# A change to a kernel

A Trainium2 kernel in Tile. Each change is traced through the code before it is run; then its result is given, and at the end why.

## The reference

~~~python
import numpy as np
import jax
import jax.numpy as jnp
def _softmax(x, axis=-1):
    return jax.nn.softmax(x, axis=axis)
def _gelu(x):
    return jax.nn.gelu(x, approximate=True)
def _silu(x):
    return jax.nn.silu(x)
def _sigmoid(x):
    return jax.nn.sigmoid(x)
def _layernorm(x, axis=-1, eps=1e-5):
    m = jnp.mean(x, axis=axis, keepdims=True)
    v = jnp.var(x, axis=axis, keepdims=True)
    return (x - m) / jnp.sqrt(v + eps)
def _scatter_add(tgt, idx, src, axis=0):
    return tgt.at[idx].add(src)
def _segment_sum(src, seg, n):
    return jax.ops.segment_sum(src, seg, n)
kernel_name = 'mk_adj_preln_d1_adj_1024_03d2e8'
def setup_inputs(seed: int = 0):
    np.random.seed(seed)
    _w = jnp.asarray
    def _rec_inputs():
        import jax
        import jax.numpy as jnp
        _gk = jax.random.key(seed)
        x = 7.22e-05 + 1 * jax.random.normal(jax.random.fold_in(_gk, 1), (3327, 1024), jnp.float32)
        _a = jax.random.bernoulli(jax.random.fold_in(_gk, 2), 0.00240457, (3327, 3327))
        _a = jnp.logical_or(_a, jnp.swapaxes(_a, -1, -2))
        _a = jnp.logical_or(_a, jnp.eye(3327, dtype=bool))
        adj = _a.astype(jnp.int32)
        return x, adj
    x, adj = _rec_inputs()
    def _L0_gnn_setup():
        import jax, jax.numpy as jnp
        import numpy as np
        N, D, O = (8192, 1024, 1024)
        key = jax.random.key(seed)
        ks = jax.random.split(key, 6)
        s = 1.0 / np.sqrt(D)
        x = jax.random.normal(ks[0], (N, D), dtype=jnp.float32)
        adj = jax.random.randint(ks[1], (N, N), 0, 2, dtype=jnp.int32)
        Wf = jax.random.normal(ks[2], (D, D), dtype=jnp.float32) * s
        Wg = jax.random.normal(ks[3], (D, D), dtype=jnp.float32) * s
        W = jax.random.normal(ks[4], (D, O), dtype=jnp.float32) * s
        bf = jnp.zeros((D,), dtype=jnp.float32)
        bg = jnp.zeros((D,), dtype=jnp.float32)
        bW = jnp.zeros((O,), dtype=jnp.float32)
        return {'x': x, 'adj': adj, 'Wf': Wf, 'bf': bf, 'Wg': Wg, 'bg': bg, 'W': W, 'bW': bW}
    _L0_gnn_all = _L0_gnn_setup()
    _L0_gnn_in = {k: v for k, v in _L0_gnn_all.items() if k in ('Wf', 'bf', 'Wg', 'bg', 'W', 'bW', )}
    del _L0_gnn_all
    return {
        "x": x,
        "adj": adj,
        "L0_gnn_Wf": _L0_gnn_in["Wf"],
        "L0_gnn_bf": _L0_gnn_in["bf"],
        "L0_gnn_Wg": _L0_gnn_in["Wg"],
        "L0_gnn_bg": _L0_gnn_in["bg"],
        "L0_gnn_W": _L0_gnn_in["W"],
        "L0_gnn_bW": _L0_gnn_in["bW"],
    }
def reference(x, adj, L0_gnn_Wf, L0_gnn_bf, L0_gnn_Wg, L0_gnn_bg, L0_gnn_W, L0_gnn_bW):
    import jax
    import jax.numpy as jnp
    def _L0_gnn_ref(x, adj, Wf, bf, Wg, bg, W, bW):
        import jax, jax.numpy as jnp
        import numpy as np
        N, D, O = (8192, 1024, 1024)
        NEG = jnp.float32(-9000000000000000.0)
        f = x @ Wf + bf
        g = x @ Wg + bg
        e = jax.nn.relu(f @ g.T)
        scores = jnp.where(adj > 0, e, NEG)
        attention = jax.nn.softmax(scores, axis=1)
        x_W = x @ W + bW
        return attention @ x_W
    h = jnp.maximum(_layernorm(x, axis=-1), 0.0)
    x = x + _L0_gnn_ref(h, adj, L0_gnn_Wf, L0_gnn_bf, L0_gnn_Wg, L0_gnn_bg, L0_gnn_W, L0_gnn_bW)
    return x
~~~

## The kernel

This version passes the check below. Parts that the changes do not touch are left out, as marked.

~~~python
from contextlib import ExitStack, contextmanager
import concourse.bass as bass
import concourse.tile as tile
from concourse import mybir
from concourse.masks import make_identity, make_lower_triangular, make_upper_triangular
from concourse._compat import with_exitstack
FP = mybir.dt.float32
I32 = mybir.dt.int32
AF = mybir.ActivationFunctionType
ALU = mybir.AluOpType
AX = mybir.AxisListType
PSUM = bass.MemoryType.PSUM
# ... lines 13 to 15 left out
EPS = 1e-5
BF = mybir.dt.bfloat16
SEG = 16
KM = 40
KL = 24
MORE = 2
NBIN = 48
CAPS = [37, 25, 23, 22, 21, 21, 20, 20, 19, 19, 18, 18, 17, 17, 17, 16, 16, 15, 15, 15, 14, 14, 13, 13, 12, 11]
ORDER = [24, 15, *range(15), *range(16, 24), 25]
# ... lines 25 to 28 left out
LAG = 2
# ... lines 30 to 42 left out
):
    nc = tc.nc
    N, D = x.shape
    O = W.shape[1]
    P = 128
    CB = 512
    KD = D // P
    NT = (N + P - 1) // P
    NB = (N + CB - 1) // CB
    TPB = CB // P
    OH = O // CB
# ... lines 54 to 58 left out
    const = ctx.enter_context(tc.tile_pool(name="const", bufs=1))
    big = ctx.enter_context(tc.tile_pool(name="big", bufs=1))
    dram = ctx.enter_context(tc.tile_pool(name="dram", bufs=1, space=DRAM))
    ident = const.tile([P, P], FP, name="ident")
    make_identity(nc, ident)
    eps = const.tile([P, 1], FP, name="eps")
# ... lines 65 to 70 left out
    with tc.tile_pool(name="weights", bufs=2) as wpool:
# ... lines 72 to 76 left out
        with tc.tile_pool(name="ln", bufs=3) as ln, tc.tile_pool(name="lnc", bufs=1) as lnc, tc.tile_pool(
            name="p_tr", bufs=3, space=PSUM
        ) as p_tr, tc.tile_pool(name="p_xw", bufs=4, space=PSUM) as p_xw:
            bW_sb = lnc.tile([P, O], FP, name="bW_sb")
            def normed_T(t):
                n = rows(t)
                xt = ln.tile([P, D], FP, name="xt")
                nc.sync.dma_start(xt[:n], x[t * P : t * P + n, :])
                st = ln.tile([P, D // CB, 6], FP, name="st")
# ... lines 86 to 121 left out
            W_sb = load_weight(W, "W_sb")
# ... lines 123 to 131 left out
        with tc.tile_pool(name="stage", bufs=2) as stage, tc.tile_pool(
# ... lines 133 to 165 left out
    small = ctx.enter_context(tc.tile_pool(name="small", bufs=4))
    p_s = ctx.enter_context(tc.tile_pool(name="p_s", bufs=2, space=PSUM))
    p_t = ctx.enter_context(tc.tile_pool(name="p_t", bufs=2, space=PSUM))
    p_o = ctx.enter_context(tc.tile_pool(name="p_o", bufs=1, space=PSUM))
# ... lines 170 to 256 left out
def edge_path(ctx: ExitStack, tc: tile.TileContext, x, adj, Wf, bf, Wg, bg, W, bW, out, flag):
    nc = tc.nc
    N, D = x.shape
    O = W.shape[1]
    P = 128
    CB = 512
    KD = D // P
    QB = 342
    QW = 3 * QB
    NT = (N + P - 1) // P
    OH = O // CB
    SW = -(-N // SEG)
    PW = KL + 1
# ... lines 270 to 275 left out
    const = ctx.enter_context(tc.tile_pool(name="const", bufs=1))
    wts = ctx.enter_context(tc.tile_pool(name="wts", bufs=1))
    wgpool = ctx.enter_context(tc.tile_pool(name="wg", bufs=1))
    dram = ctx.enter_context(tc.tile_pool(name="dram", bufs=1, space=DRAM))
    hd = dram.tile([N, D], FP, name="hd")
    pd = dram.tile([N, PW], I32, name="pd")
    cd = dram.tile([N, SEG * 8], FP, name="cd")
    ident = const.tile([P, P], FP, name="ident")
    make_identity(nc, ident)
    iotak = const.tile([P, KM], FP, name="iotak")
    nc.gpsimd.iota(iotak, pattern=[[1, KM]], base=0, channel_multiplier=0, allow_small_or_imprecise_dtypes=True)
    bads = const.tile([P, 3], FP, name="bads")
    nc.gpsimd.memset(bads, 0.0)
    perm = const.tile([P, NT], I32, name="perm")
    final = const.tile([P, 1], I32, name="final")
    A_sb = wts.tile([P, KD, QW], FP, name="A_sb")
    vb = wts.tile([P, QW], FP, name="vb")
    qpool = ctx.enter_context(tc.tile_pool(name="q", bufs=2))
    def gather(to, table, idx, **kw):
        return nc.gpsimd.indirect_dma_start(
            out=to,
            out_offset=None,
            in_=table,
            in_offset=bass.IndirectOffsetOnAxis(ap=idx, axis=0),
            **kw,
        )
    with ExitStack() as part1:
        pool1 = lambda name, bufs, **kw: part1.enter_context(tc.tile_pool(name=name, bufs=bufs, **kw))
        ln = pool1("ln", 6)
        wT = pool1("wT", 2)
        c1 = pool1("c1", 1)
        lnj = pool1("lnj", 1)
        cpool = pool1("cand", 2)
        candp = pool1("candp", 4)
        kpool = pool1("key", 5)
        p_tr = pool1("p_tr", 2, space=PSUM)
        p_mm = pool1("p_mm", 4, space=PSUM)
        p_c = pool1("p_c", 1, space=PSUM)
        HW = SEG // 2 * SW
# ... lines 315 to 329 stand in the diff
        bgT = c1.tile([P, KD], FP, name="bgT")
        rs, xs, stats, cands = {}, {}, {}, {}
        def load_adj(t, parts=((0, N),)):
            n = rows(t)
            r = rs[t] = kpool.tile([P, N], FP, name="r")
            for c0, c1_ in parts:
                for b, m in pieces(t):
                    nc.sync.dma_start(r.bitcast(I32)[b : b + m, c0:c1_], adj[t * P + b : t * P + b + m, c0:c1_])
        def load_x(t):
            xt = xs[t] = ln.tile([P, D], FP, name="xt")
            for b, m in pieces(t):
                nc.sync.dma_start(xt[b : b + m], x[t * P + b : t * P + b + m, :])
        def load_w(w, c):
            nc.sync.dma_start(A_sb[:, c, :D], w[c * P : (c + 1) * P, :])
        def degrees(t, parts=((0, N),)):
            n, r = rows(t), rs[t]
            a = r.bitcast(I32)
            for i, (b, e) in enumerate(parts):
                to = deg[:n, t : t + 1] if not i else half[:n]
                nc.scalar.activation(r[:n, b:e], a[:n, b:e], AF.Sign, accum_out=to)
                if i:
                    nc.scalar.activation(deg[:n, t : t + 1], deg[:n, t : t + 1], AF.Identity, bias=half[:n])
        def keys(t, eng):
            n, r = rows(t), rs[t]
            for b, e in HALVES:
                eng.tensor_mul(r[:n, b:e], r[:n, b:e], iotaj[:n, b:e])
        def measured(t, on_vector):
            n, xt = rows(t), xs[t]
            stats[t] = ln.tile([P, 1], FP, name="nmr"), ln.tile([P, 1], FP, name="rstd")
            if on_vector:
                st = lnj.tile([P, D // CB, 6], FP, name="st")
                for c in range(D // CB):
                    nc.vector.bn_stats(st[:n, c, :], xt[:n, c * CB : (c + 1) * CB])
                xs[t, 0] = mv = ln.tile([P, 2], FP, name="mv")
                nc.vector.bn_aggr(mv[:n], st[:n])
        def rooted(t):
            n, xt = rows(t), xs[t]
            nmr, rstd = stats[t]
            if (t, 0) in xs:
                mv = xs[t, 0]
                nc.scalar.activation(nmr[:n], mv[:n, 0:1], AF.Copy, scale=-1.0)
                nc.scalar.activation(rstd[:n], mv[:n, 1:2], AF.Sqrt, bias=eps[:n])
            else:
                sums = lnj.tile([P, 2], FP, name="sums")
                j = lnj.tile([P, D], BF, name="lnj")
                nc.scalar.activation(j[:n], xt[:n], AF.Copy, accum_out=sums[:n, 0:1])
                nc.scalar.activation(nmr[:n], sums[:n, 0:1], AF.Copy, scale=-1.0 / D)
                j = lnj.tile([P, D], BF, name="lnj")
                nc.scalar.activation(j[:n], xt[:n], AF.Square, bias=nmr[:n], accum_out=sums[:n, 1:2])
                nc.scalar.activation(rstd[:n], sums[:n, 1:2], AF.Sqrt, bias=eps[:n], scale=1.0 / D)
        def inverted(t):
            rstd = stats[t][1]
            nc.vector.reciprocal(rstd[: rows(t)], rstd[: rows(t)])
        def scaled(t):
            n, xt = rows(t), xs[t]
            nmr, rstd = stats[t]
            nc.scalar.activation(nmr[:n], nmr[:n], AF.Copy, scale=rstd[:n])
            nc.scalar.activation(xt[:n], xt[:n], AF.Relu, bias=nmr[:n], scale=rstd[:n])
        def store_h(t):
            for b, m in pieces(t):
                nc.sync.dma_start(hd[t * P + b : t * P + b + m, :], xs[t][b : b + m])
        def store_left(t):
            for b, m in pieces(t):
                nc.sync.dma_start(cd[t * P + b : t * P + b + m, :], cands[t][b : b + m])
        def store_lists(t0, t1):
            full = min(t1, N // P)
            if full > t0:
                nc.sync.dma_start(
                    pd[t0 * P : full * P, :].rearrange("(t p) k -> p t k", p=P), pay[:, t0:full, :]
                )
            if t1 > full:
                for b, m in pieces(full):
                    nc.sync.dma_start(pd[full * P + b : full * P + b + m, :], pay[b : b + m, full, :])
        def segments(t, s0, s1):
            n, r = rows(t), rs[t]
            if not s0:
                cands[t] = candp.tile([P, SEG * 8], FP, name="cand")
            for s in range(s0, s1):
                nc.vector.max(cands[t][:n, s * 8 : s * 8 + 8], r[:n, s * SW : min(N, (s + 1) * SW)])
        def listed(t):
            n, cand = rows(t), cands[t]
            u = t % BATCH if t < NT - 2 else 0
            lst = held[:, NBIN + u * KL : NBIN + (u + 1) * KL]
            nc.vector.tensor_scalar(
                pos[:n], cand[:n], 0.0, None, op0=ALU.is_gt, op1=ALU.add, accum_out=cnt[:n, t : t + 1]
            )
            for i in range(0, KL, 8):
                nc.vector.max(lst[:n, i : i + 8], cand[:n])
                if i + 8 < KL:
                    nc.vector.match_replace(cand[:n], lst[:n, i : i + 8], cand[:n], 0.0)
            if t >= NT - 2 or u == BATCH - 1:
                nc.vector.tensor_scalar(
                    pay[:n, t - u : t + 1, :KL],
                    held[:n, NBIN : NBIN + (u + 1) * KL].rearrange("p (t k) -> p t k", k=KL),
                    1.0, -1.0, op0=ALU.max, op1=ALU.add,
                )
        def one_hot(t0, t1):
            n = rows(t0)
            nc.vector.tensor_tensor(
                oh[:n, t0:t1, :],
                iotad[:n, None, :].to_broadcast([n, t1 - t0, NBIN]),
                deg[:n, t0:t1, None].to_broadcast([n, t1 - t0, NBIN]),
                op=ALU.is_equal,
            )
        def before(t):
            nc.tensor.matmul(pre, tri, oh[:, t, :], start=(t == 0), stop=False, skip_group_check=True)
        def after(t):
            nc.tensor.matmul(pre, low, oh[:, t, :], start=False, stop=(t == NT - 1), skip_group_check=True)
        def placed(t):
            n = rows(t)
            hit = cpool.tile([P, NBIN], FP, name="hit")
            nc.vector.scalar_tensor_tensor(
                hit[:n], pre[:n], 1.0, oh[:n, t, :], op0=ALU.mult, op1=ALU.mult, accum_out=rp[:n, t : t + 1]
            )
        emptied1 = []
        def empty():
            while emptied1:
                emptied1.pop(0)()
        def transposed(to, wr):
            for g in range(0, KD, 4):
                ps = p_tr.tile([P, 4, P], FP, name="ps_tr")
                for k in range(4):
                    nc.tensor.transpose(ps[:, k, :], wr[:, (g + k) * P : (g + k + 1) * P], ident)
                emptied1.append(lambda g=g, ps=ps: nc.scalar.copy(to[:, g : g + 4, :], ps))
        WfTs = {}
        def factor(c):
            WfTs[c] = wT.tile([P, KD, P], FP, name="WfT")
            transposed(WfTs[c], A_sb[:, c, :D])
        def factor_b():
            WfTs[KD] = wT.tile([P, KD, P], FP, name="WfT")
            nc.scalar.copy(WfTs[KD], bfT[:, :, None].to_broadcast([P, KD, P]))
        def product(c, o):
            ps = p_mm.tile([P, CB], FP, name="ps_A")
            for k in range(KD):
                nc.tensor.matmul(
                    ps[:, :QB], WfTs[c][:, k, :], WgT[:, k, o : o + QB], start=(k == 0), stop=(k == KD - 1)
                )
            to = A_sb[:, c, o : o + QB] if c < KD else vb[:, o : o + QB]
            emptied1.append(lambda: nc.scalar.copy(to, ps[:, :QB]))
        steps = []
        for c in [KD, *range(KD)]:
            nxt = 0 if c == KD else c + 1
            steps.append((product, c, 0))
            if nxt < KD:
                steps.append((factor, nxt))
            steps += [(product, c, QB), (product, c, 2 * QB)]
        S0, S1 = 4, 22
        plan = {i: [] for i in range(NT)}
# ... lines 478 to 491 stand in the diff
            load_adj(2)
            load_w(Wg, 2)
            load_w(Wg, 3)
            load_adj(3)
            load_adj(4)
            for c in range(4, KD):
                load_w(Wg, c)
            degrees(0, HALVES)
# ... lines 500 to 544 stand in the diff
                        empty()
# ... lines 546 to 551 stand in the diff
                for t in of(at_scale, i):
                    scaled(t)
                segments(i, SEG // 2, SEG)
                if i + 5 < NT:
                    load_adj(i + 5)
# ... lines 557 to 585 stand in the diff
                    store_lists(i - BATCH, i)
# ... lines 587 to 624 stand in the diff
            above = work[:, : NT * NBIN].rearrange("p (t d) -> p t d", d=NBIN)
            wide = work.bitcast(BF)[:, 2 * NT * NBIN :]
            ohs, place, slots = (
                wide[:, o * NT * NT : (o + w) * NT * NT] for o, w in ((0, 1), (1, 2), (3, 1))
            )
            ohs = ohs.rearrange("p (t s) -> p t s", s=NT)
            place = place.rearrange("p (t a s) -> p t a s", a=2, s=NT)
            slots = slots.rearrange("p (t s) -> p t s", s=NT)
            ohp = kpool.tile([P, N], FP, name="r").bitcast(BF)[:, : NT * P].rearrange("p (t d) -> p t d", d=P)
            incl = c1.tile([P, NBIN], FP, name="incl")
# ... lines 635 to 640 stand in the diff
            nc.vector.tensor_add(ranki, rank, rp)
            lo = c1.tile([P, NT], I32, name="lo")
# ... lines 643 to 654 stand in the diff
            nc.vector.tensor_tensor(
# ... lines 656 to 699 stand in the diff
            segments(last, 0, SEG)
            listed(last)
            store_lists(last, NT)
            store_left(last)
            over = c1.tile([P, 1], FP, name="over")
            nc.vector.tensor_scalar(over, part, float(rows(NT - 1)), float(N), op0=ALU.is_ge, op1=ALU.mult)
            nc.vector.tensor_tensor(final, perm[:, NT - 1 : NT], over, op=ALU.add)
            ne = c1.tile([P, NT], FP, name="ne")
            nc.vector.tensor_tensor(ne, deg, cnt, op=ALU.not_equal)
            nc.vector.tensor_reduce(bads[:, 0:1], ne, AX.X, ALU.max)
            nc.vector.tensor_scalar(ne, deg, 1.0, None, op0=ALU.is_lt)
            nc.vector.tensor_reduce(bads[:, 1:2], ne, AX.X, ALU.max)
            nc.vector.tensor_tensor(slots, ohs, caps[:, None, :].to_broadcast([P, NT, NT]), op=ALU.mult)
            has = c1.tile([P, NT], FP, name="has")
            nc.vector.tensor_reduce(has, slots, AX.X, ALU.add)
            nc.vector.scalar_tensor_tensor(ne, has, 1.0, deg, op0=ALU.max, op1=ALU.is_lt)
            nc.vector.tensor_reduce(bads[:, 2:3], ne, AX.X, ALU.max)
    bWb = ctx.enter_context(tc.tile_pool(name="bW", bufs=1, reuse_waits="tile")).tile([P, O], FP, name="bWb")
    nc.sync.dma_start(bWb, bW[None, :].to_broadcast([P, O]))
    psp = ctx.enter_context(tc.tile_pool(name="ps", bufs=3, reuse_waits="tile"))
    gpool = ctx.enter_context(tc.tile_pool(name="G", bufs=26, reuse_waits="tile"))
    mpool = ctx.enter_context(tc.tile_pool(name="more", bufs=1, reuse_waits="tile"))
    hTpool = ctx.enter_context(tc.tile_pool(name="hT", bufs=1, reuse_waits="tile"))
# ... lines 723 to 725 left out
    small = ctx.enter_context(tc.tile_pool(name="small", bufs=2, reuse_waits="tile"))
    p_q = ctx.enter_context(tc.tile_pool(name="p_q", bufs=2, space=PSUM, reuse_waits="tile"))
    p_t = ctx.enter_context(tc.tile_pool(name="p_t", bufs=2, space=PSUM, reuse_waits="tile"))
    p_y = ctx.enter_context(tc.tile_pool(name="p_y", bufs=1, space=PSUM, reuse_waits="tile"))
    p_o = ctx.enter_context(tc.tile_pool(name="p_o", bufs=2, space=PSUM, reuse_waits="tile"))
    def transposed2(to, of):
        for g in range(0, KD, 4):
            ps = p_t.tile([P, 4, P], FP, name="ps_t")
            for k in range(4):
                ins = nc.tensor.transpose(ps[:, k, :], of[:, (g + k) * P : (g + k + 1) * P], ident)
            copied = nc.scalar.copy(to[:, g : g + 4, :], ps)
        return copied, ins
    st = {}
    queue = {}
    @contextmanager
    def in_line():
        with ExitStack() as both:
            for ins in queue.values():
                both.enter_context(tc.issue_after(ins.ins))
            yield
    banks = {}
    def filled(pool, name, row, w, at, fresh=False):
        ps = pool.tile([P, CB], FP, name=name)
        if fresh:
            nc.tensor.matmul(ps, ident, A_sb[:, 0, :CB], start=True, stop=True)
        o = at * w % row.shape[1]
        banks[name, at] = ps
        return nc.scalar.copy(ps[:, :w], row[:, o : o + w])
# ... lines 754 to 760 stand in the diff
        fetch_list(s)
        fetch_rows(s)
    def fetch_list(s):
        pi = st[s]["pi"] = psp.tile([P, PW], I32, name="pi")
        gather(pi, pd[:, :], perm[:, s : s + 1])
    def fetch_rows(s):
        hp = st.setdefault(s, {})["hp"] = gpool.tile([P, D], FP, name="G")
        return gather(hp, hd[:, :], perm[:, s : s + 1])
    def prepare(s):
        e = st[s]
        pi = e["pi"]
        hT = hTpool.tile([P, KD, P], FP, name="hT")
        with in_line():
            copied, ins = transposed2(hT, e["hp"])
        if queue:
            queue["act"], queue["pe"] = copied, ins
        e["q"] = qpool.tile([P, QW], FP, name="q")
        e["ps_q"] = []
        for i, o in enumerate(range(0, QW, QB)):
            at = 3 * ORDER.index(s) + i
            ps = banks.pop(("ps_q", at))
            e["ps_q"].append(ps)
            with in_line():
                for k in range(KD):
                    ins = nc.tensor.matmul(
                        ps[:, :QB], hT[:, k, :], A_sb[:, k, o : o + QB], start=False, stop=(k == KD - 1),
                        skip_group_check=True,
                    )
            if queue:
                queue["pe"] = ins
            if not i:
                emptied(s, i)
        if not queue:
            prepared(s)
    def emptied(s, i):
        e = st[s]
        at = 3 * ORDER.index(s) + i
        with in_line():
            ins = nc.scalar.copy(e["q"][:, i * QB : (i + 1) * QB], e["ps_q"][i][:, :QB])
            if at + 2 < 3 * NT:
                ins = filled(p_q, "ps_q", vb, QB, at + 2)
        if queue:
            queue["act"] = ins
    def prepared(s):
        emptied(s, 1)
        emptied(s, 2)
        listed(s)
    def listed(s):
        e = st[s]
        pi = e["pi"]
        df = pi.bitcast(FP)[:, KL : KL + 1]
        mask = e["mask"] = small.tile([P, KM], FP, name="mask")
        nc.vector.tensor_scalar(mask, iotak, df, NEG, op0=ALU.is_ge, op1=ALU.mult)
        e["sc"] = small.tile([P, KM], FP, name="sc")
        if s == NT - 1:
            e["x"] = gpool.tile([P, O], FP, name="G")
            gather(e["x"], x[:, :], perm[:, s : s + 1])
        e["edges"] = [pi[:, k : k + 1] for k in range(KL)]
        if s >= MORE:
            return
        ct = xpool.tile([P, O], FP, name="res")[:, : SEG * 8]
        with tc.issue_after(st["gathered"].ins):
            gather(ct, cd[:, :], perm[:, s : s + 1])
        found = mpool.tile([P, KM - KL + 8], FP, name="found")
        for i in range(0, KM - KL + 8, 8):
            nc.vector.max(found[:, i : i + 8], ct)
            if i < KM - KL:
                nc.vector.match_replace(ct, found[:, i : i + 8], ct, 0.0)
        more = mpool.tile([P, KM - KL], I32, name="more")
        nc.vector.tensor_scalar(more, found[:, 8:], 1.0, -1.0, op0=ALU.max, op1=ALU.add)
        e["edges"] += [more[:, k : k + 1] for k in range(KM - KL)]
    G = {}
# ... lines 833 to 839 stand in the diff
                junk, g, e["q"][:, :D], 1.0, e["q"][:, D : D + 1], op0=ALU.mult, op1=ALU.add,
                accum_out=e["sc"][:, k : k + 1],
            )
    def softmax(s, k0, k1, last):
        e = st[s]
        sc = e["sc"][:, k0:k1]
        nc.vector.scalar_tensor_tensor(sc, sc, 0.0, e["mask"][:, k0:k1], op0=ALU.max, op1=ALU.add)
        nm = small.tile([P, 1], FP, name="nm")
        nc.vector.tensor_reduce(nm, sc, AX.X, ALU.max, negate=True)
        if k0:
            nc.vector.tensor_tensor(nm, nm, e["nm"], op=ALU.min)
        l = small.tile([P, 1], FP, name="l")
        with in_line():
            nc.scalar.activation(sc, sc, AF.Exp, bias=nm, accum_out=l)
        if k0:
            al = small.tile([P, 1], FP, name="al")
            nc.scalar.activation(al, e["nm"], AF.Exp, bias=nm, scale=-1.0)
            nc.vector.scalar_tensor_tensor(l, e["l"], al, l, op0=ALU.mult, op1=ALU.add)
        if last:
            rs = small.tile([P, 1], FP, name="rs")
# ... lines 860 to 866 left out
    def on_tensor(s, k0, k1):
        m = min(max(0, CAPS[s] - (7 if s in ORDER[-2:] else 12)), k1 - k0 - 2) if s not in ORDER[:2] else (k1 - k0) // 2
        ks = range(max(k0, 1), k1)
        return [k for i, k in enumerate(ks) if (i + 1) * m // len(ks) > i * m // len(ks)]
    def sum_transposed(e, g, first, last):
        if first:
            e["yT"] = p_y.tile([P, KD, P], FP, name="yT_ps")
        for c in range(KD):
            ins = nc.tensor.matmul(
                e["yT"][:, c, :], g[:, c * P : (c + 1) * P], ident, is_transpose=True,
# ... lines 877 to 897 left out
    def project(s):
# ... lines 899 to 905 left out
        for o in range(OH):
            ps = banks.pop(("ps_o", OH * ORDER.index(s) + o))
            with in_line():
                for k in range(KD):
                    ins = nc.tensor.matmul(
# ... lines 911 to 915 left out
    def result(s):
        e = st[s]
        r = e["r"] = xpool.tile([P, O], FP, name="res")
        for o in range(OH):
# ... lines 920 to 923 left out
            at = OH * ORDER.index(s) + o + 2
            with in_line():
                ins = nc.scalar.copy(to, ps)
                if at < OH * NT:
                    ins = filled(p_o, "ps_o", bWb, CB, at)
            queue["act"] = ins
        if s < NT - 1:
            gather(r, x[:, :], perm[:, s : s + 1], compute_op=ALU.add)
    def finish(s):
        with tc.issue_after(st["gathered"].ins):
            ins = nc.gpsimd.indirect_dma_start(
                out=out[:, :],
                out_offset=bass.IndirectOffsetOnAxis(ap=perm[:, s : s + 1] if s < N // P else final, axis=0),
                in_=st[s]["r"],
# ... lines 938 to 941 left out
        tc.declare_no_dep(ins.ins, group="results", reason="other rows")
        tc.add_to_no_dep_group("results", ins.ins)
    def failed():
        worst = small.tile([P, 1], FP, name="bad")
        nc.vector.tensor_reduce(worst, bads, AX.X, ALU.max)
        onesf = small.tile([P, 1], FP, name="onesf")
        nc.vector.memset(onesf, 1.0)
        ps = p_t.tile([P, 4, P], FP, name="ps_t")[:, 0, :]
        nc.tensor.matmul(ps[0:1, 0:1], worst, onesf, start=True, stop=True)
        nc.vector.tensor_copy(flag[0:1, 0:1], ps[0:1, 0:1])
        return nc.values_load(flag[0:1, 0:1], min_val=0, max_val=1 << 20)
    units = []
    for s in ORDER:
        cap = CAPS[s]
        first = FIRST if cap - FIRST <= LARGEST else (cap + 1) // 2
        units += [(s, 0, first), (s, first, cap)] if cap > ONE_CHUNK else [(s, 0, cap)]
    done = set()
    def dots(s, ks):
        for k in ks:
# ... lines 961 to 972 stand in the diff
        at = ORDER.index(s)
        if at and last and at + 2 < NT:
# ... lines 975 to 981 stand in the diff
            s2, a, b = units[i + 1]
            dots(s2, range(a, min(b, a + AHEAD)))
        if done_with and last:
            finish(done_with.pop())
        combine(s, k0, k1, last)
        if rest:
            rest()
            rest = None
        if last:
            if at:
                result(ORDER[at - 1])
                done_with.append(ORDER[at - 1])
            if at + 2 < NT:
                prepare(ORDER[at + 2])
            def rest(s=s, at=at):
                if at + 2 < NT:
                    prepared(ORDER[at + 2])
                project(s)
            if not at or i + 1 == len(units) or units[i + 1][2] == CAPS[units[i + 1][0]]:
                rest()
                rest = None
            if at + 2 == NT - 1:
                bad = failed()
    finish(done_with.pop())
    result(ORDER[-1])
    finish(ORDER[-1])
    return bad
def kernel_body(tc: tile.TileContext, x, adj, Wf, bf, Wg, bg, W, bW, out):
    nc = tc.nc
    with tc.tile_pool(name="flag", bufs=1) as fpool:
        flag = fpool.tile([1, 1], I32, name="flag")
        bad = edge_path(tc, x, adj, Wf, bf, Wg, bg, W, bW, out, flag)
        with tc.If(bad > 0):
            dense_path(tc, x, adj, Wf, bf, Wg, bg, W, bW, out)
# ... lines 1016 to 1018 left out
def kernel(**inputs):
# ... lines 1020 to 1026 left out
    for name in _INS:
        a = _np.ascontiguousarray(inputs[name])
        arrays[f"in_{name}_dram"] = a
        args.append(nc.dram_tensor(f"in_{name}_dram", a.shape, _mybir.dt.from_np(a.dtype), kind="ExternalInput").ap())
    x = arrays["in_x_dram"]
    args.append(nc.dram_tensor("out_0_dram", x.shape, _mybir.dt.from_np(x.dtype), kind="ExternalOutput").ap())
# ... lines 1033 to 1036 left out
~~~

## The check

Each version is built for the chip and then run in the instruction-level simulator with its race detector on. The run must end, and the outputs must be finite and agree with the reference within bounds. A version can fail by a data race, a semaphore race, a deadlock, NaN or inf, wrong values, a read of memory that it has not written, or a refusal by the build. The simulator fills memory that was never written with NaN and refuses most reads of bytes that still belong to an earlier tile. Tile gives a tile its slot at its first write; tiles of one tag take their slots in the order in which the code first writes them, while other ready work may be reordered; a deadlock over slots is found when the kernel is built. The race detector takes semaphore waits and drains, with what follows from them, as order. Queue order serves between TensorE's matmuls and transposes, except in the row-tile case below; on another engine it does not order a compute instruction's write after an earlier compute instruction's read, whatever the distance. It also counts as data races, when nothing orders them, two engines on one PSUM bank and 32-partition quadrant, reads included; two matmuls from different row tiles of one tiling mode into one bank and quadrant; and two Pool instructions in which different Q7 cores both read or both write the same 16 partitions, the cores being counted from each operand's start partition. A wait on an engine's compute instruction covers its earlier compute instructions. Most reads of SBUF or PSUM bytes last written under another tensor's name are refused, padding included.

## Change 1, to the kernel above

~~~diff
--- before.py
+++ after.py
@@ -315,15 +315,9 @@
         HALVES = ((0, HW), (HW, N))
         BATCH = 4
         iotaj = c1.tile([P, N], FP, name="iotaj")
-        for b, e in HALVES:
-            nc.gpsimd.iota(
-                iotaj[:, b:e], pattern=[[1, e - b]], base=b + 1, channel_multiplier=0, allow_small_or_imprecise_dtypes=True
-            )
         eps = c1.tile([P, 1], FP, name="eps")
-        nc.gpsimd.memset(eps, EPS)
         pay = c1.tile([P, NT, PW], I32, name="pay")
         deg = pay.bitcast(FP)[:, :, KL]
-        nc.gpsimd.memset(deg, 1.0)
         half = c1.tile([P, 1], FP, name="half")
         WgT = wgpool.tile([P, KD, QW], FP, tag="wg", name="WgT")
         bfT = c1.tile([P, KD], FP, name="bfT")
@@ -478,14 +472,49 @@
         for j, step in enumerate(steps):
             plan[S0 + j * (S1 - S0) // len(steps)].append(step)
         wants = {c: i for i in plan for step in plan[i] if step[0] is factor for c in [step[1]]}
-        at_load = {t: t + 2 for t in range(20)} | {20: 21, 21: 22, 22: 22, 23: 23, 24: 23, 25: 23}
-        at_stats = {t: t + 4 for t in range(18)} | {18: 22, 19: 22, 20: 23, 21: 23}
-        at_scale = {t: t + 5 for t in range(18)} | {18: 23, 19: 23}
+        at_load = {t: t + 2 for t in range(18)} | {18: 20, 19: 21, 20: 21, 21: 22, 22: 22, 23: 22, 24: 22}
+        at_stats = {t: t + 4 for t in range(16)} | {16: 20, 17: 20, 18: 21, 19: 22, 20: 22}
+        at_scale = {t: t + 5 for t in range(16)} | {16: 21, 17: 21, 18: 22}
         of = lambda table, i: [t for t in range(NT) if table.get(t) == i]
         with tc.manual_schedule(engines={
             mybir.EngineType.SP, mybir.EngineType.Activation, mybir.EngineType.Pool, mybir.EngineType.DVE, mybir.EngineType.PE
         }):
             load_adj(0, HALVES)
+            iotap = c1.tile([P, P], FP, name="iotap")
+            nc.gpsimd.iota(iotap, pattern=[[1, P]], base=0, channel_multiplier=0, allow_small_or_imprecise_dtypes=True)
+            for b, e in HALVES:
+                nc.gpsimd.iota(
+                    iotaj[:, b:e], pattern=[[1, e - b]], base=b + 1, channel_multiplier=0, allow_small_or_imprecise_dtypes=True
+                )
+            held = p_c.tile([P, NBIN + BATCH * KL + SEG * 8], FP, name="held")
+            iotad, pos = held[:, :NBIN], held[:, NBIN + BATCH * KL :]
+            nc.scalar.copy(iotad, iotap[:, :NBIN])
+            nc.gpsimd.memset(deg, 1.0)
+            nc.gpsimd.memset(eps, EPS)
+            nc.gpsimd.memset(WgT[:, :, D:], 0.0)
+            nc.gpsimd.dma_start(bfT, bf.rearrange("(k p) -> p k", p=P))
+            nc.gpsimd.dma_start(bgT, bg.rearrange("(k p) -> p k", p=P))
+            cnt = c1.tile([P, NT], FP, name="cnt")
+            nc.gpsimd.memset(cnt, 1.0)
+            rp = c1.tile([P, NT], FP, name="rp")
+            nc.gpsimd.memset(rp, float(P * 2 * NT))
+            oh = c1.tile([P, NT, NBIN], BF, name="oh")
+            nc.gpsimd.memset(oh[:, NT - 1, :], 0.0)
+            pre = p_c.tile([P, NBIN], FP, name="pre")
+            tri = c1.tile([P, P], BF, name="tri")
+            make_upper_triangular(nc, tri, val=1.0, diag=False)
+            low = c1.tile([P, P], BF, name="low")
+            make_lower_triangular(nc, low, val=1.0, diag=True)
+            part = c1.tile([P, 1], FP, name="part_no")
+            nc.gpsimd.iota(
+                part, pattern=[[0, 1]], base=0, channel_multiplier=1, allow_small_or_imprecise_dtypes=True
+            )
+            onesd = c1.tile([P, NBIN], FP, name="onesd")
+            nc.gpsimd.memset(onesd, 1.0)
+            caps = c1.tile([P, NT], FP, name="caps")
+            for j, cap in enumerate(CAPS):
+                nc.gpsimd.memset(caps[:, j : j + 1], float(cap))
+            nc.gpsimd.tensor_copy(WgT[:, :, D], bgT)
             load_adj(1)
             load_w(Wg, 0)
             load_w(Wg, 1)
@@ -500,45 +529,13 @@
             keys(0, nc.vector)
             degrees(1)
             keys(1, nc.gpsimd)
-            nc.gpsimd.memset(WgT[:, :, D:], 0.0)
-            nc.gpsimd.dma_start(bfT, bf.rearrange("(k p) -> p k", p=P))
-            nc.gpsimd.dma_start(bgT, bg.rearrange("(k p) -> p k", p=P))
-            held = p_c.tile([P, NBIN + BATCH * KL + SEG * 8], FP, name="held")
-            iotad, pos = held[:, :NBIN], held[:, NBIN + BATCH * KL :]
-            iotap = c1.tile([P, P], FP, name="iotap")
-            nc.gpsimd.iota(iotap, pattern=[[1, P]], base=0, channel_multiplier=0, allow_small_or_imprecise_dtypes=True)
-            nc.scalar.copy(iotad, iotap[:, :NBIN])
-            cnt = c1.tile([P, NT], FP, name="cnt")
-            nc.gpsimd.memset(cnt, 1.0)
-            rp = c1.tile([P, NT], FP, name="rp")
-            nc.gpsimd.memset(rp, float(P * 2 * NT))
-            oh = c1.tile([P, NT, NBIN], BF, name="oh")
-            nc.gpsimd.memset(oh[:, NT - 1, :], 0.0)
-            pre = p_c.tile([P, NBIN], FP, name="pre")
             for c in range(2):
                 transposed(WgT[:, :, c * P : (c + 1) * P], A_sb[:, c, :D])
                 empty()
             counted = 0
-            for i in range(NT - 2):
+            for i in range(NT - 3):
                 degrees(i + 2)
                 keys(i + 2, nc.gpsimd)
-                if i == 0:
-                    tri = c1.tile([P, P], BF, name="tri")
-                    make_upper_triangular(nc, tri, val=1.0, diag=False)
-                    low = c1.tile([P, P], BF, name="low")
-                    make_lower_triangular(nc, low, val=1.0, diag=True)
-                if i == 1:
-                    part = c1.tile([P, 1], FP, name="part_no")
-                    nc.gpsimd.iota(
-                        part, pattern=[[0, 1]], base=0, channel_multiplier=1, allow_small_or_imprecise_dtypes=True
-                    )
-                    onesd = c1.tile([P, NBIN], FP, name="onesd")
-                    nc.gpsimd.memset(onesd, 1.0)
-                    nc.gpsimd.tensor_copy(WgT[:, :, D], bgT)
-                if i == 2:
-                    caps = c1.tile([P, NT], FP, name="caps")
-                    for j, cap in enumerate(CAPS):
-                        nc.gpsimd.memset(caps[:, j : j + 1], float(cap))
                 if i < 3:
                     for c in (2 * i + 2, 2 * i + 3):
                         transposed(WgT[:, :, c * P : (c + 1) * P], A_sb[:, c, :D])
@@ -546,6 +543,12 @@
                 if i == 3:
                     factor_b()
                 empty()
+                if i % BATCH == BATCH - 2:
+                    one_hot(i - 2, i + 2)
+                if i > LAG:
+                    if counted:
+                        after(counted - 1)
+                    before(counted)
                 segments(i, 0, SEG // 2)
                 for t in of(at_scale, i):
                     inverted(t)
@@ -557,29 +560,21 @@
                 for c in range(KD):
                     if wants[c] - 2 == i:
                         load_w(Wf, c)
-                if i % BATCH == BATCH - 2:
-                    one_hot(i + 2 - BATCH, i + 2) if i < BATCH else one_hot(i - 2, i + 2)
                 for t in of(at_stats, i):
                     measured(t, t % 2)
                 for t in of(at_stats, i):
                     rooted(t)
-                if i > LAG:
-                    if counted:
-                        after(counted - 1)
-                    before(counted)
                 for step in plan[i]:
                     step[0](*step[1:])
                 listed(i)
-                if i > LAG:
-                    placed(counted)
-                    counted += 1
-                    for t in range(counted, min(NT - 2, counted + max(0, i - (NT - 6)))):
+                for t in range(counted, counted + (1 if i < NT - 5 else 2) if i > LAG else 0):
+                    if t > counted:
                         after(t - 1)
                         before(t)
-                        placed(t)
-                        counted = t + 1
+                    placed(t)
+                counted = t + 1 if i > LAG else 0
                 for t in of(at_load, i):
-                    load_x(t) if t < NT - 2 else None
+                    load_x(t) if t < NT - 3 else None
                 if i:
                     store_left(i - 1)
                 if i % BATCH == 0 and i:
@@ -587,38 +582,41 @@
                 for t in of(at_scale, i):
                     store_h(t)
                 for t in of(at_load, i):
-                    load_x(t) if t >= NT - 2 else None
-            assert counted == NT - 2, counted
+                    load_x(t) if t >= NT - 3 else None
             late, last = NT - 2, NT - 1
+            degrees(last)
+            keys(last, nc.gpsimd)
             empty()
-            for t in (NT - 6, NT - 5):
+            one_hot(late, last)
+            one_hot(last, NT)
+            for t in (NT - 7, NT - 6):
                 inverted(t)
                 scaled(t)
-            store_left(NT - 3)
-            store_lists(NT - 2 - BATCH, NT - 2)
+            store_left(NT - 4)
+            store_h(NT - 7)
+            load_x(last)
             store_h(NT - 6)
-            store_h(NT - 5)
-            one_hot(late, last)
-            one_hot(last, NT)
-            after(NT - 3)
-            before(late)
-            segments(late, 0, 4)
-            measured(NT - 3, True)
-            placed(late)
-            after(late)
-            before(last)
-            segments(late, 4, 8)
-            placed(last)
-            after(last)
+            measured(NT - 5, True)
+            rooted(NT - 5)
             measured(NT - 4, False)
             rooted(NT - 4)
+            s = 0
+            after(counted - 1)
+            for t in range(counted, NT):
+                before(t)
+                segments(NT - 3, s, s + 2)
+                s += 2
+                placed(t)
+                after(t)
+                if t == NT - 3:
+                    for u in (NT - 5, NT - 4):
+                        inverted(u)
+                    for u in (NT - 5, NT - 4):
+                        scaled(u)
+                        store_h(u)
+            segments(NT - 3, s, s + 1)
+            measured(NT - 3, True)
             rooted(NT - 3)
-            inverted(NT - 4)
-            inverted(NT - 3)
-            scaled(NT - 4)
-            scaled(NT - 3)
-            store_h(NT - 4)
-            store_h(NT - 3)
             measured(late, False)
             rooted(late)
             work = kpool.tile([P, N], FP, name="r")
@@ -635,6 +633,9 @@
             nc.vector.tensor_tensor_scan(incl, onesd, pre, 0.0, op0=ALU.mult, op1=ALU.add)
             nc.vector.tensor_scalar(incl, incl, -1.0, float(N), op0=ALU.mult, op1=ALU.add)
             nc.vector.tensor_mul(above, oh, incl[:, None, :].to_broadcast([P, NT, NBIN]))
+            inverted(NT - 3)
+            scaled(NT - 3)
+            store_h(NT - 3)
             rank = c1.tile([P, NT], FP, name="rank")
             nc.vector.tensor_reduce(rank, above, AX.X, ALU.add)
             ranki = c1.tile([P, NT], I32, name="ranki")
@@ -643,12 +644,17 @@
             nc.vector.tensor_scalar(lo, ranki, P - 1, None, op0=ALU.bitwise_and)
             hi = c1.tile([P, NT], I32, name="hi")
             nc.vector.tensor_scalar(hi, ranki, 7, None, op0=ALU.logical_shift_right)
+            inverted(late)
+            scaled(late)
+            store_h(late)
+            measured(last, True)
+            rooted(last)
             nc.vector.tensor_tensor(
                 ohp, lo[:, :, None].to_broadcast([P, NT, P]), iotap[:, None, :].to_broadcast([P, NT, P]), op=ALU.is_equal
             )
-            inverted(late)
-            scaled(late)
-            store_h(late)
+            inverted(last)
+            scaled(last)
+            store_h(last)
             nc.vector.tensor_tensor(
                 ohs, hi[:, :, None].to_broadcast([P, NT, NT]), iotap[:, None, :NT].to_broadcast([P, NT, NT]), op=ALU.is_equal
             )
@@ -656,44 +662,54 @@
                 place[:, :, 0, :], ohs, iotap[:, :NT, None].to_broadcast([P, NT, NT]), op=ALU.mult
             )
             nc.vector.tensor_scalar(place[:, :, 1, :], ohs, part, None, op0=ALU.mult)
-            measured(last, False)
-            rooted(last)
             ps = p_mm.tile([P, CB], FP, name="ps_A")
             for t in range(NT):
                 nc.tensor.matmul(
                     ps[:, : 2 * NT], ohp[:, t, :], place[:, t, :, :].rearrange("p a s -> p (a s)"),
                     start=(t == 0), stop=(t == NT - 1),
                 )
-            segments(late, 8, 12)
-            inverted(last)
-            scaled(last)
-            store_h(last)
-            W_sb = wgpool.tile([P, KD, QW], FP, tag="wg", name="W_sb")[:, :, :O]
-            nc.sync.dma_start(W_sb, W.rearrange("(k p) o -> p k o", p=P))
+            segments(NT - 3, s + 1, SEG)
             tens = c1.tile([P, NT], FP, name="tens")
             nc.vector.tensor_copy(tens, ps[:, NT : 2 * NT])
             nc.vector.scalar_tensor_tensor(tens, ps[:, :NT], float(P), tens, op0=ALU.mult, op1=ALU.add)
             nc.vector.tensor_scalar(perm, tens, float(N - 1), None, op0=ALU.min)
-            s0 = ORDER[0]
-            hp0 = ln.tile([P, D], FP, name="xt")
-            gather(hp0, hd[:, :], perm[:, s0 : s0 + 1])
-            q0 = qpool.tile([P, QW], FP, name="q")
-            pq = []
-            for i in range(3):
-                pq.append(p_mm.tile([P, CB], FP, name="ps_A"))
-                nc.tensor.matmul(pq[i], ident, A_sb[:, 0, :CB], start=True, stop=True)
-                nc.scalar.copy(pq[i][:, :QB], vb[:, i * QB : (i + 1) * QB])
-            hT0 = wT.tile([P, KD, P], FP, name="WfT")
-            transposed(hT0, hp0)
-            empty()
-            for i in range(3):
+            hps = []
+            for s in ORDER[:2]:
+                hps.append(ln.tile([P, D], FP, name="xt"))
+                gather(hps[-1], hd[:, :], perm[:, s : s + 1])
+            W_sb = wgpool.tile([P, KD, QW], FP, tag="wg", name="W_sb")[:, :, :O]
+            nc.gpsimd.dma_start(W_sb, W.rearrange("(k p) o -> p k o", p=P))
+            def bank(i, fresh):
+                ps = p_mm.tile([P, CB], FP, name="ps_A")
+                if fresh:
+                    nc.tensor.matmul(ps, ident, A_sb[:, 0, :CB], start=True, stop=True)
+                nc.scalar.copy(ps[:, :QB], vb[:, i * QB : (i + 1) * QB])
+                return ps
+            def third(ps, hT, i):
                 for k in range(KD):
                     nc.tensor.matmul(
-                        pq[i][:, :QB], hT0[:, k, :], A_sb[:, k, i * QB : (i + 1) * QB], start=False, stop=(k == KD - 1),
+                        ps[:, :QB], hT[:, k, :], A_sb[:, k, i * QB : (i + 1) * QB], start=False, stop=(k == KD - 1),
                         skip_group_check=True,
                     )
-                nc.scalar.copy(q0[:, i * QB : (i + 1) * QB], pq[i][:, :QB])
-            segments(late, 12, SEG)
+            qs = [qpool.tile([P, QW], FP, name="q") for s in ORDER[:2]]
+            hTs = [wT.tile([P, KD, P], FP, name="WfT") for s in ORDER[:2]]
+            pq = [bank(i, True) for i in range(3)]
+            transposed(hTs[0], hps[0])
+            empty()
+            pq.append(bank(0, True))
+            third(pq[0], hTs[0], 0)
+            transposed(hTs[1], hps[1])
+            empty()
+            for j in range(6):
+                if j < 5:
+                    third(pq[j + 1], hTs[(j + 1) // 3], (j + 1) % 3)
+                nc.scalar.copy(qs[j // 3][:, j % 3 * QB : (j % 3 + 1) * QB], pq[j][:, :QB])
+                if j < 2:
+                    pq.append(bank(j + 1, False))
+            listed(NT - 3)
+            store_lists(NT - 2 - BATCH, NT - 2)
+            store_left(NT - 3)
+            segments(late, 0, SEG)
             listed(late)
             store_lists(late, last)
             store_left(late)
@@ -754,7 +770,7 @@
     one = small.tile([P, 1], FP, name="one")
     tc.keep_in_program_order(nc.scalar.activation(one, ident[:, :1], AF.Exp))
     for at in range(2):
-        filled(p_q, "ps_q", vb, QB, 3 + at, True)
+        filled(p_q, "ps_q", vb, QB, 6 + at, True)
         filled(p_o, "ps_o", bWb, CB, at, True)
     def fetch(s):
         st[s] = {}
@@ -833,7 +849,8 @@
     def dot(s, k, behind=None):
         e = st[s]
         g = G[s, k] = gpool.tile([P, D], FP, name="G")
-        st["gathered"] = gather(g, hd[:, :], e["edges"][k])
+        with tc.issue_after(st["gate"].ins) if s == ORDER[1] else ExitStack():
+            st["gathered"] = gather(g, hd[:, :], e["edges"][k])
         junk = jpool.tile([P, D], BF, name="junk")
         with tc.issue_after(behind.ins) if behind else ExitStack():
             nc.vector.tensor_tensor_reduce(
@@ -961,12 +978,13 @@
             if (s, k) not in done:
                 done.add((s, k))
                 dot(s, k, st[ORDER[-2]].get("summed") if s == ORDER[-1] else None)
-    e = st[ORDER[0]] = {"q": q0, "pi": psp.tile([P, PW], I32, name="pi")}
-    with tc.issue_after(fetch_rows(ORDER[1]).ins):
-        gather(e["pi"], pd[:, :], perm[:, ORDER[0] : ORDER[0] + 1])
-        fetch_list(ORDER[1])
-    listed(ORDER[0])
-    prepare(ORDER[1])
+    for j, s in enumerate(ORDER[:2]):
+        st[s] = {"q": qs[j]}
+        fetch_list(s)
+        listed(s)
+    dots(ORDER[0], range(CAPS[ORDER[0]]))
+    with tc.issue_after(st["gathered"].ins):
+        st["gate"] = nc.gpsimd.tensor_copy(small.tile([P, 1], FP, name="gate"), qs[1][:, QB : QB + 1])
     rest, done_with = None, []
     for i, (s, k0, k1) in enumerate(units):
         last = k1 == CAPS[s]
@@ -975,7 +993,7 @@
             fetch(ORDER[at + 2])
         dots(s, range(k0, k1))
         if not at:
-            with tc.issue_after(st["gathered"].ins):
+            with tc.issue_after(st["gate"].ins):
                 fetch(ORDER[2])
         softmax(s, k0, k1, last)
         if i + 1 < len(units):
~~~

### Trace

**1. Diff in order.**
- Setup: the Pool writes of `iotaj`, `eps` and `deg` move inside `manual_schedule`.
- Tables: `at_load`, `at_stats`, `at_scale` change near the end. They touch tag "xt" (6 slots) and the statistics.
- Start block: `iotap`, `held`, `WgT[:, :, D:]`, `bfT`, `bgT`, `cnt`, `rp`, `oh`, `pre`, `tri`, `low`, `part`, `onesd` and `caps` are set early.
- Loop: `range(NT - 3)`. `one_hot` and `after`/`before` move ahead of `segments`; `placed` is regrouped.
- Tail: tile 23 is finished after the loop, and statistics 21..25 are reordered.
- Queries: two are computed in part 1, with `hps`, `hTs`, `qs`, `pq` (tag "ps_A", 4 banks). W loads on Pool.
- Part 2: `filled(..., 6 + at)`, a new `gate` tile, `dots` before the loop, and `issue_after` on the gate.

**2. Early writes.** Sizes are N=3327, NT=26, SW=208, last tile 127 rows. Is anything read before its write? `iotad` is copied from `iotap[:, :NBIN]` after its iota. `deg` is memset before `degrees(0)`, `eps` before `rooted`, and `iotaj` before `keys(0)`. `bgT` is loaded before `tensor_copy(WgT[:, :, D], bgT)`, and the memset of `WgT[:, :, D:]` precedes that copy. Both Pool operands start at partition 0, so each core rewrites its own partitions. `oh[:, NT - 1, :]` is zeroed before `one_hot(last, NT)` writes 127 rows. Pool never touches `held` or `pre`: the copy into `iotad` is on ScalarE, as the Trainium skill's PSUM page requires.

**3. Adjacency slots, 5.** Trip i loads tile i+5 after `segments(i, SEG // 2, SEG)`. Trip 0 loads r5, trip 10 loads r15, trip 20 loads r25 into r20's slot. Trips 21 and 22 load none. `degrees(i + 2)` ends at 24, and the tail adds 25. `work` then needs r21's slot and `ohp` needs r22's. Both were segmented inside the loop, so holding r23, r24 and r25 costs nothing. That makes five live tiles, exactly the pool.

**4. Counting order.** The range expression parses as `(counted + ...) if i > LAG else 0`, so trips 0..2 are empty. Trip 3 does `before(0)`, `placed(0)`, counted=1. Trip 20 ends with 18. Trip 21 does `after(17)`, `before(18)`, `placed(18)`, `after(18)`, `before(19)`, `placed(19)`, giving 20. Trip 22 reaches 22. The tail does `after(21)`, then 22, 23, 24, 25, with the last `after(25)` carrying stop=True. Every tile passes once.
Is `oh` ready? Trip 22 calls `one_hot(20, 24)` before `before(20)`; its deg columns end at 23 and `degrees(23)` ran in trip 21. Tiles 24 and 25 get theirs before the tail loop. The matmuls are accumulating on `pre` from start at t=0 only, and no other group shares that tile's bank.

**5. Is tile 23 fully segmented?** In the tail s goes 0, 2, 4, 6 and ends at 8. Then `segments(NT - 3, s, s + 1)` does 8, and `segments(NT - 3, s + 1, SEG)` does 9..15, before `for s in ORDER[:2]` rebinds s. The cand tile is created at s0=0. `listed(23)` has u=3 and reads held lists of 20, 21, 22, which nothing overwrote, since `listed(late)` with u=0 comes later. `store_lists(20, 24)` follows `listed(23)`. Trip 20 already stored 16..19. The tail also has `store_left(22)` and `store_left(23)`.

**6. xt slots: can SP block itself?** A load of t+6 must follow `store_h(t)` in SP order. Tile 18 loads at trip 20, after store 12 at 17. Tiles 19 and 20 at 21 need 13 and 14 (trips 18, 19). Tiles 21, 22, 23 at 22 need 15, 16, 17 (trips 20, 21, 21). Tile 24 at 22 needs 18, stored in trip 22; `load_x(t) if t >= NT - 3` stands after `store_h`. Tile 25 needs 19, and `store_h(NT - 7)` stands right before `load_x(last)`. `hps[0]` and `hps[1]` need 20 and 21, both stored earlier. No cycle on this tag.

**7. Statistics chain.** 19 and 20 are rooted at trip 22, then inverted, scaled and stored. 21 and 22 are measured and rooted before the tail loop, then inverted inside it at t=23. 23, 24 and 25 follow with rooted, inverted, scaled, stored, in that order. Across engines: DVE `inverted(late)` waits for ACT `rooted(late)`, which precedes `scaled(NT - 3)` on ACT. `rooted(last)` waits for DVE `measured(last, True)`, which waits for an SP load. nmr and rstd of 25 need `scaled(19)`, already issued. All h rows are written before `gather(hps[-1], hd...)`, a tracked DRAM dependency.

**8. PSUM "ps_A".** `ps`, pq0, pq1, pq2 hold four banks. pq3 takes `ps`'s after the two reads into `tens` on DVE, which wait for nothing later. At j=0 the copy of pq0 frees its bank, and `bank(1, False)` takes the only free one; at j=1 pq5 takes pq1's. Are the written-bits set there without a fresh matmul? The PSUM page says only TensorE changes the bits, and pq0's and pq1's `start=True` matmul over all 512 columns set them. So `start=False` adds onto the ScalarE copy. Indices: j=2 runs `third(pq[3], hTs[1], 0)`, j=3 pq4 with third 1 (vb chunk 1), j=4 pq5 with third 2. Each copy to `qs` follows its matmuls. The two "ps_tr" slots are emptied between the transposes.

**9. W on Pool.** `W_sb` reuses the "wg" slot; its load waits for the last product matmuls, all planned by trip 21 and emptied. A Pool DMA is legal here, and nothing on PE before the products depends on it.

**10. Part 2.** `st[s] = {"q": qs[j]}` precedes `fetch_list`, which writes `pi` before `listed` reads it. 24 and 15 are both ≥ MORE, so neither touches `cd` or needs "gathered". `dots(24, range(12))` uses 12 of 26 G slots and `done` prevents repeats. `st["gate"]` exists before any dot of 15. The gate copy is SBUF to SBUF on Pool, the same engine as the gathers, and waits for ACT's `qs[1]` middle third, which waits on nothing from those dots. Banks 6 and 7 match `prepare(ORDER[2])` at 3*2; bank 8 comes from `emptied(s, 0)`. 6*342 % 1026 = 0, the right vb offset. The two q slots hold 24 and 15, and the third q waits for 24's dots, issued earlier. `queue` was empty through the old `prepare(ORDER[1])`, so its removal leaves the state alike.

**11. Space.** The only new tile is `gate`, 32 padded bytes in each of 2 slots. The `jpool` and `xpool` sizes are left out, so no total can be formed.

**12. Weighing.** Every reordered index and slot chain closed. The riskiest access is the non-fresh pq4 accumulation, closed by pq0's `start=True` identity matmul on the only free bank. Remaining doubt lies in unseen space and in scheduling around the gate. The forecast is that the version passes.

Verdict before the run: it passes the check (chance of passing: 80 in 100).

### Result

The version passed the check. It also gave the right result on a Trainium2 chip.

## Why change 1 passed

A near version deadlocked:

~~~text
DeadlockException: Deadlock detected!
Tile xt_1774 (needed by I-1775, InstDMACopy from kernel.py::335) is waiting for a slot of tag 'xt' (without tag= or offset=, a tile's tag is its name) of pool 'ln' (bufs=6); all of that tag's slots are held by xt_1700, xt_1702, xt_1764, xt_1766, xt_1770, xt_1772.
If the tiles on a line above must be live at the same time, raise bufs= for their tag or give some of them another tag.
  line 1050, in kernel: with _tile.TileContext(nc) as tc:
~~~

From that version to this one:

~~~diff
--- before.py
+++ after.py
@@ -473,5 +473,5 @@
             plan[S0 + j * (S1 - S0) // len(steps)].append(step)
         wants = {c: i for i in plan for step in plan[i] if step[0] is factor for c in [step[1]]}
-        at_load = {t: t + 2 for t in range(18)} | {18: 20, 19: 21, 20: 21, 21: 22, 22: 22, 23: 22, 24: 22, 25: 22}
+        at_load = {t: t + 2 for t in range(18)} | {18: 20, 19: 21, 20: 21, 21: 22, 22: 22, 23: 22, 24: 22}
         at_stats = {t: t + 4 for t in range(16)} | {16: 20, 17: 20, 18: 21, 19: 22, 20: 22}
         at_scale = {t: t + 5 for t in range(16)} | {16: 21, 17: 21, 18: 22}
@@ -595,4 +595,5 @@
             store_left(NT - 4)
             store_h(NT - 7)
+            load_x(last)
             store_h(NT - 6)
             measured(NT - 5, True)
~~~

The easiest place to break was tag "xt" of pool `ln`, with six slots. Under the printed loads, the load of tile t+6 takes the slot that `store_h(t)` releases, and both are issued by `nc.sync`, inside `manual_schedule` for SP. The load must therefore stand behind that store in program order.

After trip 22 the slots hold tiles 19 to 24: `store_h(18)` has run in that trip, and `load_x(24)` stands after it. Tile 25 needs tile 19's slot, and tile 19 is only scaled and stored after the loop. In this version `store_h(NT - 7)` stands directly before `load_x(last)`, and 25 is missing from `at_load`.

The near version had `25: 22` in `at_load` and no `load_x(last)`. Its load of tile 25 was then issued in trip 22, ahead of `store_h(NT - 7)` on the same queue. The load waited for a slot, and the store that frees one stood behind it. The message fits: an `xt` tile, needed by an `InstDMACopy`, with six other tiles holding all slots of `bufs=6`. It does not name tile indices; that `xt_1774` is tile 25 and the oldest holder tile 19 is likely, from the differing lines. The rule comes from the message and the code's fixed order.

The trace in hindsight. The forecast was right, and step 6 decided it: "`store_h(NT - 7)` stands right before `load_x(last)`" is exactly the order that the near version lacked.

Step 8 is right in "at j=1 pq5 takes pq1's". `pq` holds four entries before the loop; j=0 appends pq4 and j=1 appends pq5, which does take pq1's bank, so that count stands. Its "The PSUM page says only TensorE changes the bits" also stands.

Step 3's "That makes five live tiles, exactly the pool" recounts to `work`, `ohp`, r23, r24, r25: five.



The passing run settles the doubts about space and about scheduling around the gate. Step 11 rested on left-out pool shapes and said so; step 10's use of `q` slots rests partly on printed order only.

To carry over. When loads and stores of a rotating tag share one queue under a fixed schedule, check for each load moved near a loop's end that the store freeing its slot is issued before it, counting live tiles against `bufs`.
